# A change to a kernel

A Trainium2 kernel in Tile. Each change is traced through the code before it is run; then its result is given, and at the end why.

## The inputs

The reference program's inputs, by name, type and shape:

~~~text
x: float32 [4, 512, 256]
ctx_2048: float32 [4, 1024, 512]
mask_S_fk1: float32 [512]
mask_S_fk0: float32 [512]
L0_xattn_Wq: float32 [256, 1024]
L0_xattn_Wk: float32 [512, 1024]
L0_xattn_Wv: float32 [512, 1024]
L0_xattn_Wo: float32 [1024, 256]
L0_xattn_bo: float32 [256]
L0_xattn_token_indices_A: int32 [2]
L0_xattn_token_indices_B: int32 [2]
L1_xattn_wq: float32 [256, 256]
L1_xattn_wk: float32 [512, 64]
L1_xattn_wv: float32 [512, 64]
L1_xattn_wo: float32 [256, 256]
L1_xattn_norm_w: float32 [256]
L2_xattn_Wq: float32 [256, 1024]
L2_xattn_Wk: float32 [512, 1024]
L2_xattn_Wv: float32 [512, 1024]
L2_xattn_Wo: float32 [1024, 256]
L2_xattn_bo: float32 [256]
L2_xattn_token_indices_A: int32 [2]
L2_xattn_token_indices_B: int32 [2]
L3_xattn_Wq: float32 [256, 1024]
L3_xattn_Wk: float32 [512, 1024]
L3_xattn_Wv: float32 [512, 1024]
L3_xattn_Wo: float32 [1024, 256]
L3_xattn_bo: float32 [256]
L3_xattn_token_indices_A: int32 [2]
L3_xattn_token_indices_B: int32 [2]
~~~

## The kernel

This version passes the check below.

~~~python
from contextlib import ExitStack
import concourse.bass as bass
import concourse.tile as tile
from concourse import mybir
from concourse.masks import make_identity
from concourse._compat import with_exitstack
FP = mybir.dt.float32
I32 = mybir.dt.int32
AF = mybir.ActivationFunctionType
ALU = mybir.AluOpType
AX = mybir.AxisListType
PSUM = bass.MemoryType.PSUM
P = 128
B, S, C = 4, 512, 256
T, CT = 1024, 512
NI = S // P
NT = T // P
KC = C // P
KT = CT // P
EPS = 1e-5
SUPPRESS = 20.0
BIG = 3.0e38
class Group:
    def __init__(self, **kw):
        self.__dict__.update(kw)
@with_exitstack
def kernel_body(ctx: ExitStack, tc: tile.TileContext, a: dict, out: bass.AP):
    nc = tc.nc
    def pool(name, bufs, **kw):
        return ctx.enter_context(tc.tile_pool(name=name, bufs=bufs, **kw))
    const = pool("const", 1)
    state = pool("state", 2)
    weights = pool("weights", 2)
    proj = pool("proj", 2)
    probs = pool("probs", 6)
    probs_t = pool("probs_t", 4)
    stage = pool("stage", 2)
    small = pool("small", 8)
    ps_s = pool("ps_s", 2, space=PSUM)
    ps_m = pool("ps_m", 3, space=PSUM)
    ps_o = pool("ps_o", 1, space=PSUM)
    ident = const.tile([P, P], FP, tag="ident", name="ident")
    make_identity(nc, ident)
    ones = const.tile([P, P], FP, tag="ones", name="ones")
    nc.vector.memset(ones, 1.0)
    eps = const.tile([P, 1], FP, tag="eps", name="eps")
    nc.vector.memset(eps, EPS)
    def psum_m(name):
        return ps_m.tile([P, 512], FP, tag="m", name=name)
    ctx_t = [const.tile([P, KT, T], FP, tag=f"ctx{b}", name=f"ctx{b}") for b in range(B)]
    xs = {}
    def new_state(l, b):
        xs[l, b] = state.tile([P, KC, S], FP, tag=f"x{b}", name=f"x_{l}_{b}")
        return xs[l, b]
    def load_x(b):
        raw = probs.tile([P, NI, C], FP, tag="p", name=f"xraw{b}")
        nc.sync.dma_start(out=raw, in_=a["x"][b].rearrange("(i p) c -> p i c", p=P))
        x = new_state(0, b)
        for kc in range(KC):
            m = psum_m(f"xt_{b}_{kc}")
            for i in range(NI):
                nc.tensor.transpose(m[:, i * P : (i + 1) * P], raw[:, i, kc * P : (kc + 1) * P], ident)
            nc.vector.tensor_copy(x[:, kc, :], m)
    def load_ctx(b):
        for t in range(NT):
            raw = stage.tile([P, CT], FP, tag="raw", name=f"craw_{b}_{t}")
            nc.sync.dma_start(out=raw, in_=a["ctx_2048"][b, t * P : (t + 1) * P, :])
            m = psum_m(f"ct_{b}_{t}")
            for k in range(KT):
                nc.tensor.transpose(m[:, k * P : (k + 1) * P], raw[:, k * P : (k + 1) * P], ident)
            copy = nc.scalar.copy if t % 2 else nc.vector.tensor_copy
            copy(ctx_t[b][:, :, t * P : (t + 1) * P], m.rearrange("p (k q) -> p k q", q=P))
    def load_pair_weights(l, p):
        cols = slice(p * P, (p + 1) * P)
        w = {}
        for n, kk in (("q", KC), ("k", KT), ("v", KT)):
            w[n] = weights.tile([P, kk, P], FP, tag=f"w{n}", name=f"w{n}_{l}_{p}")
            nc.sync.dma_start(
                out=w[n], in_=a[f"L{l}_xattn_W{n}"][:, cols].rearrange("(k p) c -> p k c", p=P)
            )
        w["o"] = weights.tile([P, C], FP, tag="wo", name=f"wo_{l}_{p}")
        nc.sync.dma_start(out=w["o"], in_=a[f"L{l}_xattn_Wo"][cols, :])
        return w
    gq = {}
    def load_gq_weights():
        wq = const.tile([P, 4, KC, 4, 32], FP, tag="gwq", name="gwq")
        wo = const.tile([P, 4, C], FP, tag="gwo", name="gwo")
        nc.gpsimd.memset(wq, 0.0)
        nc.gpsimd.memset(wo, 0.0)
        raw = stage.tile([P, KC, 4, 4, 16], FP, tag="raw", name="gwq_raw")
        nc.sync.dma_start(
            out=raw.rearrange("p k g r d -> p k (g r d)"),
            in_=a["L1_xattn_wq"].rearrange("(k p) c -> p k c", p=P),
        )
        for r in range(4):
            for k in range(KC):
                nc.gpsimd.tensor_copy(wq[:, r, k, :, 0:16], raw[:, k, :, r, :])
        gq["q"] = wq
        for g in range(4):
            nc.sync.dma_start(
                out=wo[32 * g : 32 * g + 16, :, :],
                in_=a["L1_xattn_wo"][64 * g : 64 * (g + 1), :].rearrange("(r d) c -> d r c", d=16),
            )
        gq["o"] = wo
        for n in "kv":
            w = weights.tile([P, KT, 4, 32], FP, tag=f"w{n}", name=f"gw{n}")
            nc.gpsimd.memset(w, 0.0)
            raw = stage.tile([P, KT, 4, 16], FP, tag="raw", name=f"gw{n}_raw")
            nc.sync.dma_start(
                out=raw.rearrange("p k g d -> p k (g d)"),
                in_=a[f"L1_xattn_w{n}"].rearrange("(k p) c -> p k c", p=P),
            )
            for k in range(KT):
                nc.gpsimd.tensor_copy(w[:, k, :, 0:16], raw[:, k, :, :])
            gq[n] = w.rearrange("p k g d -> p k (g d)")
    masks = const.tile([P, 2, NI], FP, tag="masks", name="masks")
    def load_masks():
        for j, n in enumerate(("mask_S_fk1", "mask_S_fk0")):
            nc.sync.dma_start(out=masks[:, j, :], in_=a[n].rearrange("(i p) -> p i", p=P))
        nc.vector.tensor_scalar(masks, masks, 1.0, SUPPRESS, ALU.subtract, ALU.mult)
    def make_bias(l):
        idx_i = small.tile([P, 4], I32, tag="idx_i", name=f"idx_i{l}", bufs=1)
        for j, n in enumerate("AB"):
            nc.sync.dma_start(
                out=idx_i[:, 2 * j : 2 * j + 2],
                in_=a[f"L{l}_xattn_token_indices_{n}"].partition_broadcast(P),
            )
        idx = small.tile([P, 4], FP, tag="idx", name=f"idx{l}", bufs=1)
        wrap = small.tile([P, 4], FP, tag="wrap", name=f"wrap{l}", bufs=1)
        nc.vector.tensor_copy(idx, idx_i)
        nc.vector.tensor_scalar(wrap, idx, 0.0, float(T), ALU.is_lt, ALU.mult)
        nc.vector.tensor_tensor(idx, idx, wrap, ALU.add)
        key = probs.tile([P, T], FP, tag="p", name=f"key{l}")
        nc.gpsimd.iota(
            key, pattern=[[1, T]], base=0, channel_multiplier=0, allow_small_or_imprecise_dtypes=True
        )
        at = []
        for j in range(2):
            t = probs.tile([P, T], FP, tag="p", name=f"at{l}_{j}")
            nc.vector.tensor_scalar(t, key, idx[:, 2 * j : 2 * j + 1], None, ALU.is_equal)
            nc.vector.scalar_tensor_tensor(
                t, key, idx[:, 2 * j + 1 : 2 * j + 2], t, ALU.is_equal, ALU.max
            )
            at.append(t)
        nc.vector.scalar_tensor_tensor(at[0], at[1], 0.5, at[0], ALU.is_lt, ALU.mult)
        bias = const.tile([P, NI, T], FP, tag="bias", name=f"bias{l}")
        for i in range(NI):
            nc.vector.tensor_scalar(bias[:, i, :], at[0], masks[:, 0, i : i + 1], None, ALU.mult)
            nc.vector.scalar_tensor_tensor(
                bias[:, i, :], at[1], masks[:, 1, i : i + 1], bias[:, i, :], ALU.mult, ALU.add
            )
        return bias
    def load_column(name, tag):
        t = small.tile([P, KC], FP, tag=tag, name=tag + name, bufs=2)
        nc.sync.dma_start(out=t, in_=a[name].rearrange("(k p) -> p k", p=P))
        return t
    def project_k(g, w, b):
        kt = proj.tile([P, T], FP, tag="kt", name=f"kt_{g}")
        for n in range(2):
            m = psum_m(f"k_{g}_{n}")
            for k in range(KT):
                nc.tensor.matmul(
                    m, lhsT=w[:, k, :], rhs=ctx_t[b][:, k, n * 512 : (n + 1) * 512],
                    start=(k == 0), stop=(k == KT - 1),
                )
            nc.scalar.copy(kt[:, n * 512 : (n + 1) * 512], m)
        return kt
    def project_v(g, w, b):
        v = proj.tile([P, NT, P], FP, tag="v", name=f"v_{g}")
        for n in range(2):
            m = psum_m(f"v_{g}_{n}")
            for t in range(4):
                for k in range(KT):
                    nc.tensor.matmul(
                        m[:, t * P : (t + 1) * P],
                        lhsT=ctx_t[b][:, k, (4 * n + t) * P : (4 * n + t + 1) * P], rhs=w[:, k, :],
                        start=(k == 0), stop=(k == KT - 1),
                    )
            nc.scalar.copy(v[:, 4 * n : 4 * n + 4, :], m.rearrange("p (t q) -> p t q", q=P))
        return v
    def project_q(g, w, x, scale):
        qt = proj.tile([P, S], FP, tag="qt", name=f"qt_{g}")
        m = psum_m(f"q_{g}")
        for k in range(KC):
            nc.tensor.matmul(m, lhsT=w[:, k, :], rhs=x[:, k, :], start=(k == 0), stop=(k == KC - 1))
        nc.vector.tensor_scalar_mul(qt, m, scale)
        return qt
    def rms_norm(b, x, w):
        sq = probs.tile([P, KC, S], FP, tag="p", name=f"sq{b}")
        nc.gpsimd.tensor_tensor(sq, x, x, ALU.mult)
        m = psum_m(f"ms{b}")
        for k in range(KC):
            nc.tensor.matmul(m, lhsT=ones, rhs=sq[:, k, :], start=(k == 0), stop=(k == KC - 1))
        inv = probs.tile([P, KC, S], FP, tag="p", name=f"inv{b}")
        nc.scalar.activation(inv[:, 0, :], m, AF.Sqrt, bias=eps, scale=1.0 / C)
        nc.vector.reciprocal(inv[:, 1, :], inv[:, 0, :])
        xn = proj.tile([P, KC, S], FP, tag="xn", name=f"xn{b}", bufs=1)
        for k in range(KC):
            nc.vector.tensor_tensor(xn[:, k, :], x[:, k, :], inv[:, 1, :], ALU.mult)
            nc.vector.tensor_scalar(xn[:, k, :], xn[:, k, :], w[:, k : k + 1], None, ALU.mult)
        return xn
    def scores(u):
        g, i = u.group, u.i
        ps = [ps_s.tile([P, T], FP, tag="s", name=f"s_{u.name}_{j}") for j in range(2)]
        for n in range(2):
            for j in range(2):
                rows = slice(u.rows[j], u.rows[j] + g.width)
                nc.tensor.matmul(
                    ps[j][:, n * 512 : (n + 1) * 512],
                    lhsT=g.qt[rows, i * P : (i + 1) * P], rhs=g.kt[rows, n * 512 : (n + 1) * 512],
                    start=True, stop=True,
                )
        u.p = [probs.tile([P, T], FP, tag="p", name=f"p_{u.name}_{j}") for j in range(2)]
        nmax = small.tile([P, 2], FP, tag="nmax", name=f"nmax_{u.name}")
        u.sum = small.tile([P, 2], FP, tag="sum", name=f"sum_{u.name}")
        for j in range(2):
            if g.bias is not None:
                nc.vector.tensor_tensor_reduce(
                    out=u.p[j], in0=ps[j], in1=g.bias[:, i, :], scale=-1.0, scalar=BIG,
                    op0=ALU.add, op1=ALU.min, accum_out=nmax[:, j : j + 1],
                )
                src, sign = u.p[j], -1.0
            else:
                nc.vector.tensor_reduce(nmax[:, j : j + 1], ps[j], AX.X, ALU.max, negate=True)
                src, sign = ps[j], 1.0
            nc.scalar.activation(
                u.p[j], src, AF.Exp, bias=nmax[:, j : j + 1], scale=sign, accum_out=u.sum[:, j : j + 1]
            )
    def normalise(u):
        rec = small.tile([P, 2], FP, tag="rec", name=f"rec_{u.name}")
        nc.vector.reciprocal(rec, u.sum)
        for j in range(2):
            nc.gpsimd.tensor_scalar(u.p[j], u.p[j], rec[:, j : j + 1], 1.0, ALU.mult, ALU.mult)
    def transpose_probs(u):
        u.pt = []
        for j in range(2):
            pt = probs_t.tile([P, NT, P], FP, tag="pt", name=f"pt_{u.name}_{j}")
            for n in range(2):
                m = psum_m(f"pt_{u.name}_{j}_{n}")
                for t in range(4):
                    nc.tensor.transpose(
                        m[:, t * P : (t + 1) * P], u.p[j][:, (4 * n + t) * P : (4 * n + t + 1) * P], ident
                    )
                copy = nc.scalar.copy if n else nc.vector.tensor_copy
                copy(pt[:, 4 * n : 4 * n + 4, :], m.rearrange("p (t q) -> p t q", q=P))
            u.pt.append(pt)
    def attend(u):
        g, i = u.group, u.i
        if u.first:
            g.po = ps_o.tile([P, S], FP, tag="o", name=f"o_{g.name}")
        for t in range(NT):
            for j in range(2):
                rows = slice(u.rows[j], u.rows[j] + g.width)
                nc.tensor.matmul(
                    g.po[rows, i * P : (i + 1) * P], lhsT=g.v[:, t, rows], rhs=u.pt[j][:, t, :],
                    start=(t == 0), stop=(t == NT - 1),
                )
        if u.last:
            g.ot = proj.tile([P, S], FP, tag="ot", name=f"ot_{g.name}")
            nc.scalar.copy(g.ot, g.po)
    def project_out(u):
        if not u.last:
            return
        g = u.group
        x, acc = xs[g.l, g.b], xs.get((g.l + 1, g.b))
        if acc is None:
            acc = new_state(g.l + 1, g.b)
        for k in range(KC):
            m = psum_m(f"y_{g.name}_{k}")
            nc.tensor.matmul(m, lhsT=g.wo[:, k * P : (k + 1) * P], rhs=g.ot, start=True, stop=True)
            if not g.opens:
                nc.vector.tensor_tensor(acc[:, k, :], m, acc[:, k, :], ALU.add)
            elif g.bo is not None:
                nc.vector.scalar_tensor_tensor(
                    acc[:, k, :], m, g.bo[:, k : k + 1], x[:, k, :], ALU.add, ALU.add
                )
            else:
                nc.vector.tensor_tensor(acc[:, k, :], m, x[:, k, :], ALU.add)
        if g.ends:
            store(g.b, acc)
    def store(b, x):
        o = probs.tile([P, NI, C], FP, tag="p", name=f"out{b}")
        for h in range(NI // 2):
            m = psum_m(f"out_{b}_{h}")
            for i in range(2):
                for k in range(KC):
                    nc.tensor.transpose(
                        m[:, i * C + k * P : i * C + (k + 1) * P],
                        x[:, k, (2 * h + i) * P : (2 * h + i + 1) * P], ident,
                    )
            nc.scalar.copy(o[:, 2 * h : 2 * h + 2, :], m.rearrange("p (i c) -> p i c", c=C))
        nc.sync.dma_start(out=out[b].rearrange("(i p) c -> p i c", p=P), in_=o)
    layer = {}
    groups = []
    for l in (0, 1, 2, 3):
        if l == 1:
            for b in range(B):
                for r in range(4):
                    groups.append(Group(l=l, p=r, b=b, width=32, opens=r == 0, ends=False))
        else:
            for p in range(8):
                for b in range(B):
                    groups.append(Group(l=l, p=p, b=b, width=64, opens=p == 0, ends=l == 3 and p == 7))
    pair_w = {}
    def want_pair(l, p):
        if (l, p) not in pair_w:
            pair_w[l, p] = load_pair_weights(l, p)
        return pair_w[l, p]
    shared = {}
    def prepare(g):
        l, p, b = g.l, g.p, g.b
        g.name = f"{l}_{p}_{b}"
        if l != 1:
            w = want_pair(l, p)
            if l == 0 and p == 0:
                if b == 0:
                    load_masks()
                    layer["bo"] = load_column("L0_xattn_bo", "bo")
                    layer["bias"] = make_bias(0)
                load_x(b)
                load_ctx(b)
            elif p == 0 and b == 0:
                layer["bo"] = load_column(f"L{l}_xattn_bo", "bo")
                if l == 3:
                    layer["bias"] = make_bias(3)
            if b == 1:
                if p < 7:
                    want_pair(l, p + 1)
                elif l == 0:
                    load_gq_weights()
                    layer["norm_w"] = load_column("L1_xattn_norm_w", "nw")
                elif l == 2:
                    want_pair(3, 0)
            g.bias, g.bo, g.wo = layer["bias"], layer["bo"], w["o"]
            g.kt = project_k(g.name, w["k"], b)
            g.v = project_v(g.name, w["v"], b)
            g.qt = project_q(g.name, w["q"], xs[l, b], 0.125)
        else:
            if p == 0:
                shared["xn"] = rms_norm(b, xs[1, b], layer["norm_w"])
                shared["kt"] = project_k(g.name, gq["k"], b)
                shared["v"] = project_v(g.name, gq["v"], b)
            if b == 1 and p == 0:
                layer["bias"] = make_bias(2)
            if b == B - 1 and p == 2:
                want_pair(2, 0)
            g.bias = g.bo = None
            g.kt, g.v, g.wo = shared["kt"], shared["v"], gq["o"][:, p, :]
            wq = gq["q"][:, p].rearrange("p k g d -> p k (g d)")
            g.qt = project_q(g.name, wq, shared["xn"], 0.25)
    units = []
    for g in groups:
        of = [(i, h) for h in range(P // g.width // 2) for i in range(NI)]
        for n, (i, h) in enumerate(of):
            rows = [(2 * h + j) * g.width for j in range(2)]
            units.append(
                Group(group=g, i=i, rows=rows, first=n == 0, last=n == len(of) - 1,
                      name=f"{g.l}_{g.p}_{g.b}_{h}_{i}")
            )
    prepare(groups[0])
    stages = (scores, normalise, transpose_probs, attend, project_out)
    for n in range(len(units) + len(stages) - 1):
        for d, run in enumerate(stages):
            if 0 <= n - d < len(units):
                run(units[n - d])
        if n + 1 < len(units) and units[n + 1].first:
            prepare(units[n + 1].group)
def kernel(**inputs):
    import numpy as _np
    import concourse.bacc as _bacc
    import concourse.tile as _tile
    from concourse import mybir as _mybir
    from concourse.bass_utils import run_bass_kernel_spmd as _run
    nc = _bacc.Bacc("TRN2", target_bir_lowering=False, num_devices=1)
    arrays, args = {}, {}
    for name, value in inputs.items():
        v = _np.ascontiguousarray(value)
        arrays[f"in_{name}_dram"] = v
        args[name] = nc.dram_tensor(
            f"in_{name}_dram", v.shape, _mybir.dt.from_np(v.dtype), kind="ExternalInput"
        ).ap()
    out = nc.dram_tensor("out_0_dram", (B, S, C), _mybir.dt.float32, kind="ExternalOutput").ap()
    with _tile.TileContext(nc) as tc:
        kernel_body(tc, args, out)
    r = _run(nc, [arrays], core_ids=[0])
    return r.results[0]["out_0_dram"]
~~~

## The check

Each version is built for the chip and then run in the instruction-level simulator with its race detector on. The run must end, and the outputs must be finite and agree with the reference within bounds. A version can fail by a data race, a semaphore race, a deadlock, NaN or inf, wrong values, a read of memory that it has not written, or a refusal by the build. The simulator fills memory that was never written with NaN and refuses most reads of bytes that still belong to an earlier tile. Tile gives a tile its slot at its first write; tiles of one tag take their slots in the order in which the code first writes them, while other ready work may be reordered; a deadlock over slots is found when the kernel is built.

## Change 1, to the kernel above

~~~diff
--- before.py
+++ after.py
@@ -5,6 +5,7 @@
 from concourse.masks import make_identity
 from concourse._compat import with_exitstack
 FP = mybir.dt.float32
+BF = mybir.dt.bfloat16
 I32 = mybir.dt.int32
 AF = mybir.ActivationFunctionType
 ALU = mybir.AluOpType
@@ -19,269 +20,384 @@
 KT = CT // P
 EPS = 1e-5
 SUPPRESS = 20.0
-BIG = 3.0e38
 class Group:
     def __init__(self, **kw):
         self.__dict__.update(kw)
+        self.masked = self.l != 1
+        self.width = 64 if self.masked else 32
+        self.base = 0 if self.masked else 64 * self.h
+        self.rows = [slice(self.base + j * self.width, self.base + (j + 1) * self.width) for j in range(2)]
+        self.name = f"{self.l}_{self.b}_{self.u}"
+def units(b):
+    out = []
+    for l in range(4):
+        for u in range(8):
+            out.append(
+                Group(l=l, b=b, u=u, p=u, r=u // 2, h=u % 2, first=u == 0, last=u == 7)
+            )
+    return out
+def order():
+    streams = [units(0) + units(2), units(1) + units(3)]
+    at, out, ended, gq_ended = [0, 0], [], {}, -9
+    def ready(s):
+        if at[s] == len(streams[s]):
+            return False
+        g, n = streams[s][at[s]], len(out)
+        if g.first and g.l > 0 and n < ended[g.l - 1, g.b] + (4 if g.l == 1 else 3):
+            return False
+        return not (g.first and g.l == 1 and n < gq_ended + 2)
+    while any(at[s] < len(streams[s]) for s in range(2)):
+        want = sorted(range(2), key=lambda s: at[s] + (8.5 if s else 0))
+        s = next((s for s in want if ready(s)), None)
+        if s == 1 and at[1] == 0 and at[0] < 8:
+            s = None
+        if s is None:
+            out.append(None)
+            continue
+        g = streams[s][at[s]]
+        if g.last:
+            ended[g.l, g.b] = len(out)
+            if g.l == 1:
+                gq_ended = len(out)
+        out.append(g)
+        at[s] += 1
+    return out
 @with_exitstack
 def kernel_body(ctx: ExitStack, tc: tile.TileContext, a: dict, out: bass.AP):
     nc = tc.nc
-    def pool(name, bufs, **kw):
-        return ctx.enter_context(tc.tile_pool(name=name, bufs=bufs, **kw))
-    const = pool("const", 1)
-    state = pool("state", 2)
-    weights = pool("weights", 2)
-    proj = pool("proj", 2)
-    probs = pool("probs", 6)
-    probs_t = pool("probs_t", 4)
-    stage = pool("stage", 2)
-    small = pool("small", 8)
-    ps_s = pool("ps_s", 2, space=PSUM)
-    ps_m = pool("ps_m", 3, space=PSUM)
-    ps_o = pool("ps_o", 1, space=PSUM)
-    ident = const.tile([P, P], FP, tag="ident", name="ident")
+    def pool(name, **kw):
+        return ctx.enter_context(tc.tile_pool(name=name, bufs=1, **kw))
+    sb = pool("sb")
+    ps = pool("ps", space=PSUM)
+    def t_(shape, tag, name, bufs=1, dtype=FP):
+        return sb.tile(shape, dtype, tag=tag, name=name, bufs=bufs)
+    def ps_m(name):
+        return ps.tile([P, 512], FP, tag="m", name=name, bufs=2)
+    def ps_s(name):
+        return ps.tile([P, 1024], FP, tag="s", name=name, bufs=2)
+    def st_tile(name, shape=(P, 2, 512)):
+        return t_(list(shape), "st", name, bufs=16)
+    ctx.enter_context(tc.manual_schedule())
+    ident = t_([P, P], "ident", "ident")
     make_identity(nc, ident)
-    ones = const.tile([P, P], FP, tag="ones", name="ones")
+    ones = t_([P, P], "ones", "ones")
     nc.vector.memset(ones, 1.0)
-    eps = const.tile([P, 1], FP, tag="eps", name="eps")
+    eps = t_([P, 1], "eps", "eps")
     nc.vector.memset(eps, EPS)
-    def psum_m(name):
-        return ps_m.tile([P, 512], FP, tag="m", name=name)
-    ctx_t = [const.tile([P, KT, T], FP, tag=f"ctx{b}", name=f"ctx{b}") for b in range(B)]
-    xs = {}
-    def new_state(l, b):
-        xs[l, b] = state.tile([P, KC, S], FP, tag=f"x{b}", name=f"x_{l}_{b}")
-        return xs[l, b]
-    def load_x(b):
-        raw = probs.tile([P, NI, C], FP, tag="p", name=f"xraw{b}")
-        nc.sync.dma_start(out=raw, in_=a["x"][b].rearrange("(i p) c -> p i c", p=P))
-        x = new_state(0, b)
-        for kc in range(KC):
-            m = psum_m(f"xt_{b}_{kc}")
-            for i in range(NI):
-                nc.tensor.transpose(m[:, i * P : (i + 1) * P], raw[:, i, kc * P : (kc + 1) * P], ident)
-            nc.vector.tensor_copy(x[:, kc, :], m)
-    def load_ctx(b):
-        for t in range(NT):
-            raw = stage.tile([P, CT], FP, tag="raw", name=f"craw_{b}_{t}")
-            nc.sync.dma_start(out=raw, in_=a["ctx_2048"][b, t * P : (t + 1) * P, :])
-            m = psum_m(f"ct_{b}_{t}")
-            for k in range(KT):
-                nc.tensor.transpose(m[:, k * P : (k + 1) * P], raw[:, k * P : (k + 1) * P], ident)
-            copy = nc.scalar.copy if t % 2 else nc.vector.tensor_copy
-            copy(ctx_t[b][:, :, t * P : (t + 1) * P], m.rearrange("p (k q) -> p k q", q=P))
-    def load_pair_weights(l, p):
-        cols = slice(p * P, (p + 1) * P)
-        w = {}
-        for n, kk in (("q", KC), ("k", KT), ("v", KT)):
-            w[n] = weights.tile([P, kk, P], FP, tag=f"w{n}", name=f"w{n}_{l}_{p}")
-            nc.sync.dma_start(
-                out=w[n], in_=a[f"L{l}_xattn_W{n}"][:, cols].rearrange("(k p) c -> p k c", p=P)
-            )
-        w["o"] = weights.tile([P, C], FP, tag="wo", name=f"wo_{l}_{p}")
-        nc.sync.dma_start(out=w["o"], in_=a[f"L{l}_xattn_Wo"][cols, :])
-        return w
-    gq = {}
-    def load_gq_weights():
-        wq = const.tile([P, 4, KC, 4, 32], FP, tag="gwq", name="gwq")
-        wo = const.tile([P, 4, C], FP, tag="gwo", name="gwo")
-        nc.gpsimd.memset(wq, 0.0)
-        nc.gpsimd.memset(wo, 0.0)
-        raw = stage.tile([P, KC, 4, 4, 16], FP, tag="raw", name="gwq_raw")
-        nc.sync.dma_start(
-            out=raw.rearrange("p k g r d -> p k (g r d)"),
-            in_=a["L1_xattn_wq"].rearrange("(k p) c -> p k c", p=P),
-        )
-        for r in range(4):
-            for k in range(KC):
-                nc.gpsimd.tensor_copy(wq[:, r, k, :, 0:16], raw[:, k, :, r, :])
-        gq["q"] = wq
-        for g in range(4):
-            nc.sync.dma_start(
-                out=wo[32 * g : 32 * g + 16, :, :],
-                in_=a["L1_xattn_wo"][64 * g : 64 * (g + 1), :].rearrange("(r d) c -> d r c", d=16),
-            )
-        gq["o"] = wo
-        for n in "kv":
-            w = weights.tile([P, KT, 4, 32], FP, tag=f"w{n}", name=f"gw{n}")
-            nc.gpsimd.memset(w, 0.0)
-            raw = stage.tile([P, KT, 4, 16], FP, tag="raw", name=f"gw{n}_raw")
-            nc.sync.dma_start(
-                out=raw.rearrange("p k g d -> p k (g d)"),
-                in_=a[f"L1_xattn_w{n}"].rearrange("(k p) c -> p k c", p=P),
-            )
-            for k in range(KT):
-                nc.gpsimd.tensor_copy(w[:, k, :, 0:16], raw[:, k, :, :])
-            gq[n] = w.rearrange("p k g d -> p k (g d)")
-    masks = const.tile([P, 2, NI], FP, tag="masks", name="masks")
+    sel = t_([P, 4, 32], "sel", "sel")
+    nc.vector.tensor_copy(
+        sel, ident.rearrange("p (g d) -> p g d", d=32)[:, :, 16:17].to_broadcast([P, 4, 32])
+    )
+    def one_row(j):
+        t = ident[:, j : j + 1]
+        return t
+    part = t_([P, 5], "part", "part")
+    for n in range(3):
+        nc.vector.tensor_tensor(part[:, n : n + 1], one_row(n), one_row(3 + n), ALU.add)
+        nc.vector.tensor_tensor(part[:, n : n + 1], part[:, n : n + 1], one_row(64 + n), ALU.add)
+        nc.vector.tensor_tensor(part[:, n : n + 1], part[:, n : n + 1], one_row(67 + n), ALU.add)
+    for n in range(2):
+        nc.vector.reduce_sum(part[:, 3 + n : 4 + n], ident[:, 3 * n : 3 * n + 3], axis=AX.X)
+        rest = t_([P, 1], "rest", f"rest{n}")
+        nc.vector.reduce_sum(rest, ident[:, 64 + 3 * n : 64 + 3 * n + 3], axis=AX.X)
+        nc.vector.tensor_tensor(part[:, 3 + n : 4 + n], part[:, 3 + n : 4 + n], rest, ALU.add)
+    aug_q = t_([P, S], "aug_q", "aug_q", dtype=BF)
+    aug_k = {}
     def load_masks():
-        for j, n in enumerate(("mask_S_fk1", "mask_S_fk0")):
-            nc.sync.dma_start(out=masks[:, j, :], in_=a[n].rearrange("(i p) -> p i", p=P))
-        nc.vector.tensor_scalar(masks, masks, 1.0, SUPPRESS, ALU.subtract, ALU.mult)
-    def make_bias(l):
-        idx_i = small.tile([P, 4], I32, tag="idx_i", name=f"idx_i{l}", bufs=1)
+        m = st_tile("mask", (P, S))
+        nc.vector.memset(m, 0.0)
+        for j in range(2):
+            for n, name in enumerate(("mask_S_fk1", "mask_S_fk0")):
+                nc.sync.dma_start(
+                    out=m[64 * j + 3 * n : 64 * j + 3 * n + 3, :], in_=a[name].partition_broadcast(3)
+                )
+        nc.vector.tensor_scalar(m, m, 1.0, SUPPRESS, ALU.subtract, ALU.mult)
+        total = st_tile("mask_total", (P, S))
+        nc.vector.memset(total, 0.0)
+        for n in range(3):
+            piece = st_tile(f"mask_bf{n}", (P, S))
+            low = piece.bitcast(BF)[:, 0:S]
+            nc.vector.tensor_copy(low, m)
+            wide = st_tile(f"mask_wide{n}", (P, S))
+            nc.vector.tensor_copy(wide, low)
+            nc.vector.scalar_tensor_tensor(
+                total, wide, part[:, n : n + 1], total, ALU.mult, ALU.add
+            )
+            if n < 2:
+                nc.vector.tensor_tensor(m, m, wide, ALU.subtract)
+        nc.vector.tensor_copy(aug_q, total)
+    def make_keys(l):
+        idx_i = t_([P, 4], "idx_i", f"idx_i{l}", dtype=I32)
         for j, n in enumerate("AB"):
             nc.sync.dma_start(
                 out=idx_i[:, 2 * j : 2 * j + 2],
                 in_=a[f"L{l}_xattn_token_indices_{n}"].partition_broadcast(P),
             )
-        idx = small.tile([P, 4], FP, tag="idx", name=f"idx{l}", bufs=1)
-        wrap = small.tile([P, 4], FP, tag="wrap", name=f"wrap{l}", bufs=1)
+        idx = t_([P, 4], "idx", f"idx{l}")
+        wrap = t_([P, 4], "wrap", f"wrap{l}")
         nc.vector.tensor_copy(idx, idx_i)
         nc.vector.tensor_scalar(wrap, idx, 0.0, float(T), ALU.is_lt, ALU.mult)
         nc.vector.tensor_tensor(idx, idx, wrap, ALU.add)
-        key = probs.tile([P, T], FP, tag="p", name=f"key{l}")
+        key = st_tile(f"key{l}", (P, T))
         nc.gpsimd.iota(
             key, pattern=[[1, T]], base=0, channel_multiplier=0, allow_small_or_imprecise_dtypes=True
         )
         at = []
         for j in range(2):
-            t = probs.tile([P, T], FP, tag="p", name=f"at{l}_{j}")
+            t = st_tile(f"at{l}_{j}", (P, T))
             nc.vector.tensor_scalar(t, key, idx[:, 2 * j : 2 * j + 1], None, ALU.is_equal)
             nc.vector.scalar_tensor_tensor(
                 t, key, idx[:, 2 * j + 1 : 2 * j + 2], t, ALU.is_equal, ALU.max
             )
             at.append(t)
         nc.vector.scalar_tensor_tensor(at[0], at[1], 0.5, at[0], ALU.is_lt, ALU.mult)
-        bias = const.tile([P, NI, T], FP, tag="bias", name=f"bias{l}")
-        for i in range(NI):
-            nc.vector.tensor_scalar(bias[:, i, :], at[0], masks[:, 0, i : i + 1], None, ALU.mult)
-            nc.vector.scalar_tensor_tensor(
-                bias[:, i, :], at[1], masks[:, 1, i : i + 1], bias[:, i, :], ALU.mult, ALU.add
-            )
-        return bias
-    def load_column(name, tag):
-        t = small.tile([P, KC], FP, tag=tag, name=tag + name, bufs=2)
+        nc.vector.tensor_scalar(at[0], at[0], part[:, 3:4], None, ALU.mult)
+        aug_k[l] = t_([P, T], f"aug_k{l}", f"aug_k{l}", dtype=BF)
+        nc.vector.scalar_tensor_tensor(
+            aug_k[l], at[1], part[:, 4:5], at[0], ALU.mult, ALU.add
+        )
+    columns = {}
+    def load_column(name):
+        t = t_([P, KC], "col" + name, "col" + name)
         nc.sync.dma_start(out=t, in_=a[name].rearrange("(k p) -> p k", p=P))
-        return t
-    def project_k(g, w, b):
-        kt = proj.tile([P, T], FP, tag="kt", name=f"kt_{g}")
-        for n in range(2):
-            m = psum_m(f"k_{g}_{n}")
+        columns[name] = t
+    xs, ctx_t = {}, {}
+    def new_state(l, b):
+        xs[l, b] = t_([P, KC, S], "x", f"x_{l}_{b}", bufs=5)
+        return xs[l, b]
+    def load_parts(b, first):
+        def raw_tile(name, shape):
+            return st_tile(name, shape) if first else t_(list(shape), "stage", name)
+        def part_x():
+            raw = raw_tile(f"xraw{b}", (P, NI, C))
+            nc.sync.dma_start(out=raw, in_=a["x"][b].rearrange("(i p) c -> p i c", p=P))
+            def rest():
+                x = new_state(0, b)
+                for kc in range(KC):
+                    m = ps_m(f"xt_{b}_{kc}")
+                    for i in range(NI):
+                        nc.tensor.transpose(
+                            m[:, i * P : (i + 1) * P], raw[:, i, kc * P : (kc + 1) * P], ident
+                        )
+                    nc.scalar.copy(x[:, kc, :], m)
+            return rest
+        def part_ctx(n):
+            if n == 0:
+                ctx_t[b] = t_([P, KT, T], "ctx", f"ctx{b}", bufs=3)
+            raw = raw_tile(f"craw_{b}_{n}", (P, 2, CT))
+            nc.sync.dma_start(
+                out=raw,
+                in_=a["ctx_2048"][b, 2 * n * P : 2 * (n + 1) * P, :].rearrange("(t p) c -> p t c", p=P),
+            )
+            def rest():
+                for i in range(2):
+                    t = 2 * n + i
+                    m = ps_m(f"ct_{b}_{t}")
+                    for k in range(KT):
+                        nc.tensor.transpose(
+                            m[:, k * P : (k + 1) * P], raw[:, i, k * P : (k + 1) * P], ident
+                        )
+                    nc.scalar.copy(
+                        ctx_t[b][:, :, t * P : (t + 1) * P], m.rearrange("p (k q) -> p k q", q=P)
+                    )
+            return rest
+        return [lambda n=n: part_ctx(n) for n in range(4)] + [part_x]
+    def w_tile(g, n, kk, bufs):
+        return t_([P, kk, P], f"w{n}", f"w{n}_{g.name}", bufs=bufs)
+    def load_k(g):
+        if g.masked or g.first:
+            g.wk = load_kv(g, "k")
+    def load_kv(g, n):
+        w = w_tile(g, n, KT, 2)
+        if g.masked:
+            nc.sync.dma_start(
+                out=w,
+                in_=a[f"L{g.l}_xattn_W{n}"][:, g.p * P : (g.p + 1) * P].rearrange("(k p) c -> p k c", p=P),
+            )
+        else:
+            nc.gpsimd.memset(w, 0.0)
+            for k in range(KT):
+                nc.sync.dma_start(
+                    out=w[:, k, :].rearrange("p (g d) -> p g d", d=32)[:, :, 0:16],
+                    in_=a[f"L1_xattn_w{n}"][k * P : (k + 1) * P, :].rearrange("p (g d) -> p g d", d=16),
+                )
+        return w
+    def load_qvo(g):
+        if g.masked or g.first:
+            g.wv = load_kv(g, "v")
+        if g.masked:
+            cols = slice(g.p * P, (g.p + 1) * P)
+            g.wq = w_tile(g, "q", KC, 2)
+            nc.sync.dma_start(
+                out=g.wq, in_=a[f"L{g.l}_xattn_Wq"][:, cols].rearrange("(k p) c -> p k c", p=P)
+            )
+            g.wo = t_([P, C], "wo", f"wo_{g.name}", bufs=5)
+            nc.sync.dma_start(out=g.wo, in_=a[f"L{g.l}_xattn_Wo"][cols, :])
+        elif g.h == 0:
+            g.wq = w_tile(g, "q", KC, 2)
+            nc.gpsimd.memset(g.wq, 0.0)
+            for k in range(KC):
+                nc.sync.dma_start(
+                    out=g.wq[:, k, :].rearrange("p (g d) -> p g d", d=32)[:, :, 0:16],
+                    in_=a["L1_xattn_wq"][k * P : (k + 1) * P, :].rearrange(
+                        "p (g r d) -> p g r d", r=4, d=16
+                    )[:, :, g.r, :],
+                )
+        else:
+            g.wo = t_([P, C], "wo", f"wo_{g.name}", bufs=5)
+            nc.gpsimd.memset(g.wo, 0.0)
+            for i in range(4):
+                at = 64 * i + 16 * g.r
+                nc.sync.dma_start(out=g.wo[32 * i : 32 * i + 16, :], in_=a["L1_xattn_wo"][at : at + 16, :])
+    gq = {}
+    def k_half(g, n):
+        if n == 0:
+            g.kt = t_([P, T], "kt" if g.masked else "kt1", f"kt_{g.name}", bufs=2 if g.masked else 1)
+        m = ps_m(f"k_{g.name}_{n}")
+        for k in range(KT):
+            nc.tensor.matmul(
+                m, lhsT=g.wk[:, k, :], rhs=ctx_t[g.b][:, k, n * 512 : (n + 1) * 512],
+                start=(k == 0), stop=(k == KT - 1),
+            )
+        nc.scalar.copy(g.kt[:, n * 512 : (n + 1) * 512], m)
+    def v_half(g, n):
+        if n == 0:
+            g.v = t_([P, NT, P], "v" if g.masked else "v1", f"v_{g.name}", bufs=2 if g.masked else 1)
+        m = ps_m(f"v_{g.name}_{n}")
+        for t in range(4):
             for k in range(KT):
                 nc.tensor.matmul(
-                    m, lhsT=w[:, k, :], rhs=ctx_t[b][:, k, n * 512 : (n + 1) * 512],
+                    m[:, t * P : (t + 1) * P],
+                    lhsT=ctx_t[g.b][:, k, (4 * n + t) * P : (4 * n + t + 1) * P], rhs=g.wv[:, k, :],
                     start=(k == 0), stop=(k == KT - 1),
                 )
-            nc.scalar.copy(kt[:, n * 512 : (n + 1) * 512], m)
-        return kt
-    def project_v(g, w, b):
-        v = proj.tile([P, NT, P], FP, tag="v", name=f"v_{g}")
-        for n in range(2):
-            m = psum_m(f"v_{g}_{n}")
-            for t in range(4):
-                for k in range(KT):
+        nc.scalar.copy(g.v[:, 4 * n : 4 * n + 4, :], m.rearrange("p (t q) -> p t q", q=P))
+        if not g.masked:
+            v = g.v.rearrange("p t (g d) -> p t g d", d=32)
+            nc.vector.memset(v[:, 4 * n : 4 * n + 4, :, 16:17], 1.0)
+    def project_q(g):
+        g.qt = t_([P, S], "qt" if g.masked else "qt1", f"qt_{g.name}", bufs=2 if g.masked else 1)
+        x = xs[g.l, g.b] if g.masked else gq[g.b, "xn"]
+        m = ps_m(f"q_{g.name}")
+        for k in range(KC):
+            nc.tensor.matmul(m, lhsT=g.wq[:, k, :], rhs=x[:, k, :], start=(k == 0), stop=(k == KC - 1))
+        nc.scalar.mul(g.qt, m, 0.125 if g.masked else 0.25)
+    def rms_norm(b):
+        x, w = xs[1, b], columns["L1_xattn_norm_w"]
+        xn = t_([P, KC, S], "xn", f"xn{b}")
+        nc.gpsimd.tensor_tensor(xn, x, x, ALU.mult)
+        m = ps_m(f"ms{b}")
+        for k in range(KC):
+            nc.tensor.matmul(m, lhsT=ones, rhs=xn[:, k, :], start=(k == 0), stop=(k == KC - 1))
+        inv = t_([P, S], "ot", f"inv{b}")
+        nc.scalar.activation(inv, m, AF.Sqrt, bias=eps, scale=1.0 / C)
+        nc.vector.reciprocal(inv, inv)
+        for k in range(KC):
+            nc.vector.tensor_tensor(xn[:, k, :], x[:, k, :], inv, ALU.mult)
+            nc.vector.tensor_scalar(xn[:, k, :], xn[:, k, :], w[:, k : k + 1], None, ALU.mult)
+        gq[b, "xn"] = xn
+    def scores(g):
+        g.st = []
+        g.mx = t_([P, 2, S], "mx", f"mx_{g.name}")
+        for t in range(NT):
+            m = ps_s(f"s_{g.name}_{t}")
+            keys = slice(t * P, (t + 1) * P)
+            for j in range(2):
+                nc.tensor.matmul(
+                    m[:, j * S : (j + 1) * S], lhsT=g.kt[g.rows[j], keys], rhs=g.qt[g.rows[j], :],
+                    start=True, stop=not g.masked,
+                )
+            if g.masked:
+                for j in range(2):
                     nc.tensor.matmul(
-                        m[:, t * P : (t + 1) * P],
-                        lhsT=ctx_t[b][:, k, (4 * n + t) * P : (4 * n + t + 1) * P], rhs=w[:, k, :],
-                        start=(k == 0), stop=(k == KT - 1),
+                        m[:, j * S : (j + 1) * S], lhsT=aug_k[g.l][g.rows[j], keys],
+                        rhs=aug_q[g.rows[j], :], start=False, stop=True,
                     )
-            nc.scalar.copy(v[:, 4 * n : 4 * n + 4, :], m.rearrange("p (t q) -> p t q", q=P))
-        return v
-    def project_q(g, w, x, scale):
-        qt = proj.tile([P, S], FP, tag="qt", name=f"qt_{g}")
-        m = psum_m(f"q_{g}")
-        for k in range(KC):
-            nc.tensor.matmul(m, lhsT=w[:, k, :], rhs=x[:, k, :], start=(k == 0), stop=(k == KC - 1))
-        nc.vector.tensor_scalar_mul(qt, m, scale)
-        return qt
-    def rms_norm(b, x, w):
-        sq = probs.tile([P, KC, S], FP, tag="p", name=f"sq{b}")
-        nc.gpsimd.tensor_tensor(sq, x, x, ALU.mult)
-        m = psum_m(f"ms{b}")
-        for k in range(KC):
-            nc.tensor.matmul(m, lhsT=ones, rhs=sq[:, k, :], start=(k == 0), stop=(k == KC - 1))
-        inv = probs.tile([P, KC, S], FP, tag="p", name=f"inv{b}")
-        nc.scalar.activation(inv[:, 0, :], m, AF.Sqrt, bias=eps, scale=1.0 / C)
-        nc.vector.reciprocal(inv[:, 1, :], inv[:, 0, :])
-        xn = proj.tile([P, KC, S], FP, tag="xn", name=f"xn{b}", bufs=1)
-        for k in range(KC):
-            nc.vector.tensor_tensor(xn[:, k, :], x[:, k, :], inv[:, 1, :], ALU.mult)
-            nc.vector.tensor_scalar(xn[:, k, :], xn[:, k, :], w[:, k : k + 1], None, ALU.mult)
-        return xn
-    def scores(u):
-        g, i = u.group, u.i
-        ps = [ps_s.tile([P, T], FP, tag="s", name=f"s_{u.name}_{j}") for j in range(2)]
-        for n in range(2):
-            for j in range(2):
-                rows = slice(u.rows[j], u.rows[j] + g.width)
-                nc.tensor.matmul(
-                    ps[j][:, n * 512 : (n + 1) * 512],
-                    lhsT=g.qt[rows, i * P : (i + 1) * P], rhs=g.kt[rows, n * 512 : (n + 1) * 512],
-                    start=True, stop=True,
-                )
-        u.p = [probs.tile([P, T], FP, tag="p", name=f"p_{u.name}_{j}") for j in range(2)]
-        nmax = small.tile([P, 2], FP, tag="nmax", name=f"nmax_{u.name}")
-        u.sum = small.tile([P, 2], FP, tag="sum", name=f"sum_{u.name}")
-        for j in range(2):
-            if g.bias is not None:
-                nc.vector.tensor_tensor_reduce(
-                    out=u.p[j], in0=ps[j], in1=g.bias[:, i, :], scale=-1.0, scalar=BIG,
-                    op0=ALU.add, op1=ALU.min, accum_out=nmax[:, j : j + 1],
-                )
-                src, sign = u.p[j], -1.0
-            else:
-                nc.vector.tensor_reduce(nmax[:, j : j + 1], ps[j], AX.X, ALU.max, negate=True)
-                src, sign = ps[j], 1.0
-            nc.scalar.activation(
-                u.p[j], src, AF.Exp, bias=nmax[:, j : j + 1], scale=sign, accum_out=u.sum[:, j : j + 1]
-            )
-    def normalise(u):
-        rec = small.tile([P, 2], FP, tag="rec", name=f"rec_{u.name}")
-        nc.vector.reciprocal(rec, u.sum)
-        for j in range(2):
-            nc.gpsimd.tensor_scalar(u.p[j], u.p[j], rec[:, j : j + 1], 1.0, ALU.mult, ALU.mult)
-    def transpose_probs(u):
-        u.pt = []
-        for j in range(2):
-            pt = probs_t.tile([P, NT, P], FP, tag="pt", name=f"pt_{u.name}_{j}")
-            for n in range(2):
-                m = psum_m(f"pt_{u.name}_{j}_{n}")
-                for t in range(4):
-                    nc.tensor.transpose(
-                        m[:, t * P : (t + 1) * P], u.p[j][:, (4 * n + t) * P : (4 * n + t + 1) * P], ident
-                    )
-                copy = nc.scalar.copy if n else nc.vector.tensor_copy
-                copy(pt[:, 4 * n : 4 * n + 4, :], m.rearrange("p (t q) -> p t q", q=P))
-            u.pt.append(pt)
-    def attend(u):
-        g, i = u.group, u.i
-        if u.first:
-            g.po = ps_o.tile([P, S], FP, tag="o", name=f"o_{g.name}")
+            st = st_tile(f"st_{g.name}_{t}")
+            nc.scalar.copy(st, m.rearrange("p (j q) -> p j q", j=2))
+            g.st.append(st)
+            if t:
+                nc.vector.tensor_tensor(g.mx, g.st[0] if t == 1 else g.mx, st, ALU.max)
+    def attend(g):
+        po = ps.tile([P, S], FP, tag="o", name=f"o_{g.name}", bufs=1)
         for t in range(NT):
             for j in range(2):
-                rows = slice(u.rows[j], u.rows[j] + g.width)
                 nc.tensor.matmul(
-                    g.po[rows, i * P : (i + 1) * P], lhsT=g.v[:, t, rows], rhs=u.pt[j][:, t, :],
+                    po[g.rows[j], :], lhsT=g.v[:, t, g.rows[j]], rhs=g.st[t][:, j, :],
                     start=(t == 0), stop=(t == NT - 1),
                 )
-        if u.last:
-            g.ot = proj.tile([P, S], FP, tag="ot", name=f"ot_{g.name}")
-            nc.scalar.copy(g.ot, g.po)
-    def project_out(u):
-        if not u.last:
+        g.po = po
+        if g.masked:
+            g.psum = ps.tile([P, S], FP, tag="sum", name=f"sum_{g.name}", bufs=1)
+            for j in range(2):
+                nc.tensor.matmul(
+                    g.psum[g.rows[j], :], lhsT=ones[:, 0:64], rhs=g.acc[:, j, :], start=True, stop=True
+                )
+        else:
+            half = slice(g.base, g.base + 64)
+            if g.h == 0:
+                gq[g.b, "o"] = t_([P, S], "o1", f"o1_{g.name}")
+            nc.scalar.copy(gq[g.b, "o"][half, :], po[half, :])
+    def max_rows(g):
+        m = ps_s(f"mt_{g.name}")
+        for j in range(2):
+            for i in range(NI):
+                at = (j * NI + i) * P
+                nc.tensor.transpose(m[:, at : at + P], g.mx[:, j, i * P : (i + 1) * P], ident)
+        g.mcol = t_([P, 2 * NI], "mcol", f"mcol_{g.name}", bufs=2)
+        nc.vector.tensor_reduce(g.mcol, m.rearrange("p (n k) -> p n k", k=P), AX.X, ALU.max)
+    def max_everywhere(g):
+        g.mb = ps_s(f"mb_{g.name}")
+        for n in range(2 * NI):
+            nc.tensor.transpose(
+                g.mb[:, n * P : (n + 1) * P], g.mcol[:, n : n + 1].to_broadcast([P, P]), ident
+            )
+    def exponentials(g, t):
+        st = g.st[t]
+        nc.vector.tensor_tensor(st, st, g.mb.rearrange("p (j q) -> p j q", j=2), ALU.subtract)
+        nc.scalar.activation(st, st, AF.Exp)
+        if not g.masked or t == 0:
             return
-        g = u.group
+        if t == 1:
+            g.acc = t_([P, 2, S], "acc", f"acc_{g.name}")
+        nc.gpsimd.tensor_tensor(g.acc, g.st[0] if t == 1 else g.acc, st, ALU.add)
+    def normalise(g):
+        if g.masked:
+            g.ot = t_([P, S], "ot", f"ot_{g.name}")
+            nc.vector.reciprocal(g.ot, g.psum)
+            nc.vector.tensor_tensor(g.ot, g.po, g.ot, ALU.mult)
+        elif g.h == 1:
+            m = ps.tile([P, S], FP, tag="sum", name=f"sum_{g.name}", bufs=1)
+            nc.tensor.matmul(
+                m, lhsT=sel.rearrange("p g d -> p (g d)"), rhs=gq[g.b, "o"], start=True, stop=True
+            )
+            g.ot = t_([P, S], "ot", f"ot_{g.name}")
+            nc.vector.reciprocal(g.ot, m)
+            nc.vector.tensor_tensor(g.ot, gq[g.b, "o"], g.ot, ALU.mult)
+    def project_out(g):
+        if not g.masked and g.h == 0:
+            return
         x, acc = xs[g.l, g.b], xs.get((g.l + 1, g.b))
-        if acc is None:
+        opens = acc is None
+        if opens:
             acc = new_state(g.l + 1, g.b)
         for k in range(KC):
-            m = psum_m(f"y_{g.name}_{k}")
+            m = ps_m(f"y_{g.name}_{k}")
             nc.tensor.matmul(m, lhsT=g.wo[:, k * P : (k + 1) * P], rhs=g.ot, start=True, stop=True)
-            if not g.opens:
+            if not opens:
                 nc.vector.tensor_tensor(acc[:, k, :], m, acc[:, k, :], ALU.add)
-            elif g.bo is not None:
+            elif g.masked:
+                bo = columns[f"L{g.l}_xattn_bo"]
                 nc.vector.scalar_tensor_tensor(
-                    acc[:, k, :], m, g.bo[:, k : k + 1], x[:, k, :], ALU.add, ALU.add
+                    acc[:, k, :], m, bo[:, k : k + 1], x[:, k, :], ALU.add, ALU.add
                 )
             else:
                 nc.vector.tensor_tensor(acc[:, k, :], m, x[:, k, :], ALU.add)
-        if g.ends:
-            store(g.b, acc)
-    def store(b, x):
-        o = probs.tile([P, NI, C], FP, tag="p", name=f"out{b}")
+    def store(b):
+        x = xs[4, b]
+        o = t_([P, NI, C], "stage", f"out{b}")
         for h in range(NI // 2):
-            m = psum_m(f"out_{b}_{h}")
+            m = ps_m(f"out_{b}_{h}")
             for i in range(2):
                 for k in range(KC):
                     nc.tensor.transpose(
@@ -290,81 +406,71 @@
                     )
             nc.scalar.copy(o[:, 2 * h : 2 * h + 2, :], m.rearrange("p (i c) -> p i c", c=C))
         nc.sync.dma_start(out=out[b].rearrange("(i p) c -> p i c", p=P), in_=o)
-    layer = {}
-    groups = []
-    for l in (0, 1, 2, 3):
-        if l == 1:
-            for b in range(B):
-                for r in range(4):
-                    groups.append(Group(l=l, p=r, b=b, width=32, opens=r == 0, ends=False))
-        else:
-            for p in range(8):
-                for b in range(B):
-                    groups.append(Group(l=l, p=p, b=b, width=64, opens=p == 0, ends=l == 3 and p == 7))
-    pair_w = {}
-    def want_pair(l, p):
-        if (l, p) not in pair_w:
-            pair_w[l, p] = load_pair_weights(l, p)
-        return pair_w[l, p]
-    shared = {}
-    def prepare(g):
-        l, p, b = g.l, g.p, g.b
-        g.name = f"{l}_{p}_{b}"
-        if l != 1:
-            w = want_pair(l, p)
-            if l == 0 and p == 0:
-                if b == 0:
-                    load_masks()
-                    layer["bo"] = load_column("L0_xattn_bo", "bo")
-                    layer["bias"] = make_bias(0)
-                load_x(b)
-                load_ctx(b)
-            elif p == 0 and b == 0:
-                layer["bo"] = load_column(f"L{l}_xattn_bo", "bo")
-                if l == 3:
-                    layer["bias"] = make_bias(3)
-            if b == 1:
-                if p < 7:
-                    want_pair(l, p + 1)
-                elif l == 0:
-                    load_gq_weights()
-                    layer["norm_w"] = load_column("L1_xattn_norm_w", "nw")
-                elif l == 2:
-                    want_pair(3, 0)
-            g.bias, g.bo, g.wo = layer["bias"], layer["bo"], w["o"]
-            g.kt = project_k(g.name, w["k"], b)
-            g.v = project_v(g.name, w["v"], b)
-            g.qt = project_q(g.name, w["q"], xs[l, b], 0.125)
-        else:
-            if p == 0:
-                shared["xn"] = rms_norm(b, xs[1, b], layer["norm_w"])
-                shared["kt"] = project_k(g.name, gq["k"], b)
-                shared["v"] = project_v(g.name, gq["v"], b)
-            if b == 1 and p == 0:
-                layer["bias"] = make_bias(2)
-            if b == B - 1 and p == 2:
-                want_pair(2, 0)
-            g.bias = g.bo = None
-            g.kt, g.v, g.wo = shared["kt"], shared["v"], gq["o"][:, p, :]
-            wq = gq["q"][:, p].rearrange("p k g d -> p k (g d)")
-            g.qt = project_q(g.name, wq, shared["xn"], 0.25)
-    units = []
-    for g in groups:
-        of = [(i, h) for h in range(P // g.width // 2) for i in range(NI)]
-        for n, (i, h) in enumerate(of):
-            rows = [(2 * h + j) * g.width for j in range(2)]
-            units.append(
-                Group(group=g, i=i, rows=rows, first=n == 0, last=n == len(of) - 1,
-                      name=f"{g.l}_{g.p}_{g.b}_{h}_{i}")
-            )
-    prepare(groups[0])
-    stages = (scores, normalise, transpose_probs, attend, project_out)
-    for n in range(len(units) + len(stages) - 1):
-        for d, run in enumerate(stages):
-            if 0 <= n - d < len(units):
-                run(units[n - d])
-        if n + 1 < len(units) and units[n + 1].first:
-            prepare(units[n + 1].group)
+    groups = order()
+    place = {(g.l, g.b, g.u): n for n, g in enumerate(groups) if g is not None}
+    def at(n):
+        return groups[n] if 0 <= n < len(groups) else None
+    def share(g):
+        if not g.masked and not g.first:
+            head = groups[place[1, g.b, 0]]
+            g.kt, g.v = head.kt, head.v
+            if g.h == 1:
+                g.qt = groups[place[1, g.b, g.u - 1]].qt
+    parts = {}
+    for b in range(B):
+        first = place[0, b, 0]
+        for n, part_of in enumerate(load_parts(b, first == 0)):
+            parts.setdefault(-3 if first == 0 else first - 7 + n, []).append(part_of)
+    for n in range(-3, len(groups) + 3):
+        g, g1, g2 = at(n), at(n - 1), at(n - 2)
+        soon, next_ = at(n + 2), at(n + 1)
+        rests = [p() for p in parts.get(n, ())]
+        if n == -3:
+            load_k(at(0))
+            load_masks()
+            for l in (0, 2, 3):
+                load_column(f"L{l}_xattn_bo")
+                make_keys(l)
+            load_column("L1_xattn_norm_w")
+        if n > -3 and at(n + 3):
+            load_k(at(n + 3))
+        if soon:
+            load_qvo(soon)
+        if g:
+            share(g)
+            scores(g)
+        if g1:
+            attend(g1)
+        if g:
+            max_rows(g)
+        if g2:
+            project_out(g2)
+        if g:
+            max_everywhere(g)
+        work = []
+        for rest in rests:
+            work.append(rest)
+        if soon and (soon.masked or soon.first):
+            work += [lambda: k_half(soon, 0), lambda: k_half(soon, 1)]
+        if next_ and (next_.masked or next_.first):
+            work += [lambda: v_half(next_, 0), lambda: v_half(next_, 1)]
+        if next_ and (next_.masked or next_.h == 0):
+            work.append(lambda: project_q(next_))
+        left = list(range(NT)) if g else []
+        for i, w in enumerate(work):
+            w()
+            take = (NT * (i + 1)) // len(work) - (NT * i) // len(work)
+            for t in left[:take]:
+                exponentials(g, t)
+            left = left[take:]
+        for t in left:
+            exponentials(g, t)
+        if g1:
+            normalise(g1)
+        if soon and not soon.masked and soon.first:
+            rms_norm(soon.b)
+        if g2 and g2.l == 3 and g2.last:
+            store(g2.b)
 def kernel(**inputs):
     import numpy as _np
     import concourse.bacc as _bacc
~~~

### Trace

**Step 1. The hunks in order.**
- Module level: `BF` is added and `BIG` goes. `Group` derives width, base, rows and name. `units` and `order` build two streams of 32 units per batch, with `None` gaps.
- Pools: one SBUF pool and one PSUM pool with per-tag `bufs`: `m` 2, `s` 2 of two banks, `o` 1, `sum` 1, `st` 16, `ot` 1. `tc.manual_schedule()` is entered.
- Constants: `sel` is added; `part`, `aug_q`, `aug_k` replace the bias tensor.
- Loads: raw tiles in `st` or `stage`; `ctx` 3, `x` 5, `wk`/`wv`/`wq` 2, `wo` 5.
- Compute: scores are key-major; max by transposes; exponentials in place; sums by `acc` or by a ones column in `v`.
- `rms_norm`: the scratch `inv` takes tag `ot`.
- Driver: loop from -3 with units at n, n-1, n-2 and lookahead to n+3.

**Step 2. PSUM space.** `m` takes 2 banks, `s` takes 2×2, `o` 1 and `sum` 1. That is 8 of 8, so it fits.

**Step 3. SBUF space, in bytes per partition.** `ident`, `ones`, `sel` 1536; `aug_q` 1024; `st` 65536; `aug_k` 6144; `x` 20480; `ctx` 49152; `stage` 4096; `wk` and `wv` 8192; `wq` 2048; `wo` 5120; `kt` 8192; `kt1` 4096; `v` 8192; `v1` 4096; `qt` 4096; `qt1` 2048; `xn` 4096; `ot` 2048; `mx` 4096; `acc` 4096; `o1` 2048. These add to 210432. Twelve small slots of 32 bytes add 384, giving 210816. The Trainium skill's SBUF page leaves about 208 KiB, or 212992, after the descriptor scratch. The total fits with about 2,000 bytes to spare.

**Step 4. Is the mask bias right?** `part[:, n]` is one at rows n, 3+n, 64+n and 67+n, so `total` holds bf16 piece n in those rows and zero elsewhere. `part[:, 3]` covers rows 0-2 and 64-66, and `part[:, 4]` covers 3-5 and 67-69. The product is at0·fk1 + at1·fk0, as before. Memory under `m` is written by `memset` before the DMAs. Each j accumulates in its own bank: `m[:, j * S : (j + 1) * S]` is 2 KiB, with `start=True` on the first matmul and `start=False` on the second. The values hold.

**Step 5. Are the softmax pieces right?** `mx[key, j, q]` is reduced over t. `max_rows` transposes it and reduces along keys to `mcol[q, j*4+i]`. The broadcast transposes put that value on every partition of `mb`. `exponentials` has one PSUM input, and so does `normalise`. In layer 1, column 16 of each head in `v` is 1, and `sel` spreads row 32g+16. Rows 16-31 meet zeroed `wo` rows. GpSimd touches only SBUF tiles. These hold.

**Step 6. Slots of `st`.** At n=-3, five raw tiles are filled by DMA, then 8 mask tiles and 9 key tiles follow before the rests run. A strict ring would give tile 17 the first raw slot. The scheduler takes a slot from a free pool, and the mask tiles are already dead by then, so this closes. In steady state `scores(g)` holds 8 and `g1.st` holds 8, which is 16, and `attend(g1)` frees 8 before the next scores.

**Step 7. Weights and projections.** `wo` is loaded at n for unit n+2 and read by `project_out` for n-2 later in that iteration, so units n-2 to n+2 make five: exact. `wk` holds n+2 and n+3, two. `kt` holds n+1 and n+2 once scores(n) has been issued. `acc` is read by `attend(g1)` before `exponentials(g, 1)` starts the next.

**Step 8. The order by hand.** n=0..7 are batch 0, layer 0, because stream 0 is ready and its key, at most 7, stays below stream 1's 8.5. `ended[0,0]` is 7. At n=8 layer 1 needs n ≥ 11, so batch 1 goes in at n=8, 9 and 10. At n=11 batch 0, layer 1, u=0 is placed, with keys 8 against 11.5. The last layer-0 `project_out` is at 9, so `rms_norm` at iteration 9 has its state. Batch 0 ends layer 1 at 22, and batch 1 begins it at 27, so `kt1`, `v1`, `qt1` and `o1` do not overlap.

**Step 9. Who holds the one `ot` slot when `rms_norm` runs?** Take n=9. `g1` is at(8), batch 1, masked. `g2` is at(7). `soon` is at(11), unmasked and first. The iteration runs:
- `project_out(g2)` reads `ot` of unit 7, which frees the slot.
- `normalise(g1)` makes `g.ot = t_([P, S], "ot", ...)` for unit 8 and writes it.
- `rms_norm(soon.b)` then makes `inv = t_([P, S], "ot", f"inv{b}")` and writes it with a Sqrt activation.

The reader of unit 8's `ot` is `nc.tensor.matmul(m, lhsT=g.wo..., rhs=g.ot, ...)` in `project_out(g2)` at n=10, later in the code. `bufs` defaults to 1, so `inv` needs a slot whose release lies behind it.

**Step 10. Can later work go round it?** In code order, iteration 10 first issues `scores(at(10))` on TensorE, whose eight `s` tiles over two slots need `nc.scalar.copy(st, ...)`. Those copies stand behind the Sqrt on ScalarE, a strict FIFO by the Trainium skill's TensorE page. The Sqrt waits for the matmul of `project_out`, which stands behind the scores on TensorE, where matmuls keep program order. The cycle is closed. A reordering scheduler could hoist `project_out` past the scores, but `ctx.enter_context(tc.manual_schedule())` appears to hold the written order. Its definition is not printed, so this is the one uncertain link.

**Step 11. Remaining places.** `x` peaks at five: two per stream plus the preload. `ctx` for batch 3 is written after batch 0 has ended. `stage` is filled and drained in one iteration. No further fault appears.

**Step 12. Weighing.** The values, spaces and other slot counts hold. The `ot` slot is asked for at iteration 9 while unit 8's output still waits for its reader, and code order makes a cycle of it. The forecast is a deadlock over slots, found when the kernel is built.

Verdict before the run: it deadlocks (chance of passing: 14 in 100).

### Result

The version deadlocked.

~~~text
DeadlockException: Deadlock detected!
Tile inv0_2395 (needed by I-2396, InstActivation from kernel.py::293) is waiting for a slot of tag 'ot' of pool 'sb' (bufs=1); all of that tag's slots are held by ot_0_1_0_2387.
Tile s_0_1_2_2_2424 (needed by I-2425, InstMatmult from kernel.py::306) is waiting for a slot of tag 's' of pool 'ps' (bufs=2); all of that tag's slots are held by s_0_1_2_0_2409, s_0_1_2_1_2416.
If the tiles on a line above must be live at the same time, raise bufs= for their tag or give some of them another tag.
  line 489, in kernel: with _tile.TileContext(nc) as tc:
~~~

## Trying a fix

Step 9 found it and step 10 closed the cycle: `inv0_2395` asks for the one `ot` slot, held by `ot_0_1_0_2387`, unit 8's output; the second line is step 10's `s` wait, at `s_0_1_2_2_2424`. `inv` needs a slot that is already free.

~~~diff
--- before.py
+++ after.py
@@ -290,5 +290,5 @@
         for k in range(KC):
             nc.tensor.matmul(m, lhsT=ones, rhs=xn[:, k, :], start=(k == 0), stop=(k == KC - 1))
-        inv = t_([P, S], "ot", f"inv{b}")
+        inv = t_([P, S], "qt1", f"inv{b}")
         nc.scalar.activation(inv, m, AF.Sqrt, bias=eps, scale=1.0 / C)
         nc.vector.reciprocal(inv, inv)
~~~

At iteration 9 `qt1` is unused. For later batches `gq_ended + 2` puts `rms_norm` behind the last layer-1 `scores` that reads `qt1`, and the next `project_q` writes it one iteration later, after `inv` is consumed. Shape and count match, so the space total stays at 210816. The risk is a later fault hidden by this deadlock, in values or in the slots of `x` or `ctx`; the recounts make a pass likely. Chance of passing: 80 in 100.

The patched version passed the check.

The run confirms that with `inv` on `qt1` the build ends and the values agree; the patch was not run on a chip. It cures the fault: the patch changes nothing but the tag of `inv`, so the Sqrt no longer waits for unit 8's output to be read. "`gq_ended + 2` puts `rms_norm` behind": for batch 1 the binding gate is `ended` plus 4, iteration 27 against 24.

## Why change 1 failed

The deciding rule, from the code and the message: in a fixed written order, a one-slot tile's last reader must not wait, through its engine's order or through the tiles that work ahead of it needs, for anything that stands behind the next tile's first write. Before the change `inv` lay under `"p"` with six slots, `ot` had two slots of its own, and no `tc.manual_schedule()` held the order.

On a chip. The build stops while the instructions are being ordered, so no program exists and nothing reaches a chip.

The trace in hindsight. The forecast of the trace was right, and steps 9 and 10 decided it: the two waits that they derived are those in the message.

Two steps rested on a guess. Step 10 took `manual_schedule()` to hold the written order, and the failing result supports that. Step 6 took slots to come from a free pool rather than a strict ring; the patched version shows only that the start-up sequence builds. Step 11 expected no further fault, and the patched version showed none in the check.

To carry over. When a scratch tile is moved onto a one-slot tag in a kernel with a fixed written order, find the last reader of the tile holding that slot at that point. If that reader stands behind the scratch tile's first write, on the same engine or through work that waits for something queued after that write on its engine, the build deadlocks.
